# A change to a kernel

A Trainium2 kernel in Tile for eight cores. Each change is traced through the code before it is run; then its result is given, and at the end why.

## The inputs

From the reference program:

~~~python
kernel_name = 'mk_seq_postln_d2_jaxref_r8_84590e'
~~~

The reference program's inputs, by name, type and shape, before any split over the cores:

~~~text
L0_attn_x: bfloat16 [4, 1024, 128]
L0_attn_wq: bfloat16 [128, 1024]
L0_attn_wk_down: bfloat16 [128, 64]
L0_attn_wv_down: bfloat16 [128, 64]
L0_attn_wk_up: bfloat16 [32, 128]
L0_attn_wv_up: bfloat16 [32, 128]
L0_attn_wo: bfloat16 [1024, 128]
L0_ffn_rhs: bfloat16 [128, 128]
L1_attn_W_KQV: bfloat16 [384, 128]
L1_attn_W_O: bfloat16 [128, 128]
L1_ffn_W1: bfloat16 [512, 128]
L1_ffn_b1: bfloat16 [512]
L1_ffn_W2: bfloat16 [128, 512]
L1_ffn_b2: bfloat16 [128]
~~~

## The kernel

This version passes the check below. Parts that the changes do not touch are left out, as marked.

~~~python
import numpy as np
import concourse.bass as bass
import concourse.tile as tile
from concourse import mybir
from concourse.libnrt import (
    TRN2_NUM_CORES_PER_NODE,
    PhysicalAddress,
    get_dma_mask_from_physical,
    logical_to_physical_core_id,
)
BF = mybir.dt.bfloat16
F32 = mybir.dt.float32
ACTF = mybir.ActivationFunctionType
ALU = mybir.AluOpType
AX = mybir.AxisListType
ENG = mybir.EngineType
NODE = TRN2_NUM_CORES_PER_NODE
EPS = 1e-5
FC = 1
MAGIC = 12582912.0
GROUPS = [list(range(8))]
def input_shard_spec():
    return {}
def _phys_of(node_parity):
    return [logical_to_physical_core_id(lg, node_parity, trn_type="TRN2") for lg in range(NODE)]
def _bits(mask):
    return [e for e in range(16) if mask >> e & 1]
def _tables():
# ... lines 29 to 34 left out
    mask[0] = np.concatenate([np.tile(own, (1, 2)), np.tile(strict, (1, 2))], axis=0)
    mask[1] = np.concatenate([np.tile(own, (1, 2)), np.tile(own, (1, 2))], axis=0)
# ... lines 37 to 40 left out
    fr = np.tile(fr, (16, 1))
# ... lines 42 to 48 left out
PE_WARM, PE_WARM_AT = 0.62, 12500
LAT = {
# ... lines 51 to 54 left out
class Op:
    def __init__(self, eng, dur, fn, deps, acq, rel, ready, bias):
        self.eng, self.dur, self.fn, self.acq, self.rel, self.ready, self.bias = eng, dur, fn, acq, rel, ready, bias
        self.alts, self.cold = None, False
        if isinstance(eng, dict):
            self.alts, self.eng = eng, next(iter(eng))
            self.dur = eng[self.eng]
        self.deps = [d if isinstance(d, tuple) else (d, None) for d in deps if d is not None]
        self.users = []
        self.rank = None
class Hold:
    def __init__(self, kind):
        self.kinds = (kind,) if isinstance(kind, str) else kind
        self.kind, self.slot, self.left = None, None, 0
class Planner:
    def __init__(self, slots):
        self.ops = []
        self.bias, self.cold = 0, False
        self.slots = {k: list(range(n)) for k, n in slots.items()}
    def op(self, eng, dur, fn, *deps, acq=None, rel=None, ready=0):
        o = Op(eng, dur, fn, deps, acq, rel, ready, self.bias)
        o.cold = self.cold
        if rel is not None:
            rel.left += 1
        for d, _ in o.deps:
            d.users.append(o)
        self.ops.append(o)
        return o
    def lat(self, d, o, extra):
        return LAT[(d.eng, o.eng)] if extra is None else extra
    def pick(self, hold):
        for n, k in enumerate(hold.kinds):
            if len(self.slots[k]) > n:
                return k
        return None
    def run(self):
        for o in reversed(self.ops):
            best = 0
            for u in o.users:
                for d, e in u.deps:
                    if d is o:
                        best = max(best, u.rank + self.lat(o, u, e))
            o.rank = best + (int(o.dur * PE_WARM) if o.eng == "PE" and not o.cold else o.dur)
        free = {}
        waiting = {}
        for eng in ("PE", "DVE", "POOL", "ACT"):
            waiting[eng] = [o for o in self.ops if eng == o.eng or (o.alts and eng in o.alts)]
            free[eng] = 0
        for o in self.ops:
            o.end = None
        t, left = 0, len(self.ops)
        releases = []
        while left:
            progressed = False
            nxt = []
            for r in list(releases):
# ... lines 111 to 118 left out
            for eng, lst in waiting.items():
# ... lines 120 to 133 left out
                if cand:
                    o = max(cand, key=lambda c: c.rank + c.bias)
                    for l in waiting.values():
                        if o in l:
# ... lines 138 to 155 left out
            if not progressed:
                t = min(n for n in nxt if n > t)
def kernel(tc: tile.TileContext, ins: dict, outs: list) -> None:
    nc = tc.nc
# ... lines 160 to 167 left out
    def pool(**kw):
        g = tc.tile_pool(**kw)
        pools.append(g)
        return g.__enter__()
    K = pool(name="konst", bufs=1)
    W = pool(name="work", bufs=4)
    PP = pool(name="probs", bufs=6)
    PS = pool(name="psum", bufs=1, space=bass.MemoryType.PSUM)
    s_tiles = [PS.tile([128, 2, 512], F32, tag=f"S{i}", name=f"S{i}") for i in range(3)]
    acc_t = PS.tile([128, 512], F32, tag="acc", name="acc")
    mt_t = PS.tile([128, 512], F32, tag="mt", name="mt")
    V, A, G, T = nc.vector, nc.scalar, nc.gpsimd, nc.tensor
    def as_bf(ap):
        return ap.bitcast(BF)
    def acopy(dst, src):
        A.activation(dst, src, ACTF.Copy)
    def mm(o, l, r, start=True, stop=True, skip=False):
        T.matmul(o, lhsT=l, rhs=r, start=start, stop=stop, skip_group_check=skip)
    pid_s = nc.sync.partition_id()
    par_s, bat_s = pid_s % 2, pid_s // 2
    x = ins["L0_attn_x"]
    xk = K.tile([128, 8, 128], BF, name="xk")
    xv = x.rearrange("b (kb r two) d -> b two r kb d", two=2, r=64)
    ident = K.tile([128, 128], BF, name="ident")
    wq = K.tile([128, 1024], BF, name="wq")
    wku = K.tile([32, 128], BF, name="wku")
    wvu = K.tile([32, 128], BF, name="wvu")
    wkd = K.tile([128, 64], BF, name="wkd")
    wvd = K.tile([128, 64], BF, name="wvd")
    xres = K.tile([128, 4, 128], BF, name="xres")
    wo = K.tile([128, 8, 128], BF, name="wo")
    rhs = K.tile([128, 128], BF, name="rhs")
    wkqv = K.tile([128, 3, 128], BF, name="wkqv")
    wo1 = K.tile([128, 128], BF, name="wo1")
    w1 = K.tile([128, 4, 128], BF, name="w1")
    w2 = K.tile([128, 512], BF, name="w2")
    b1r = K.tile([4, 128], BF, name="b1r")
    bsel = K.tile([4, 4, 128], BF, name="bsel")
    b1T = K.tile([128, 4], F32, name="b1T")
    b2 = K.tile([1, 128], BF, name="b2")
    maskt = K.tile([128, 128], BF, name="maskt")
    csT = K.tile([128, 2, 2, 4, 128], BF, name="csT")
    qself = K.tile([128, 4], BF, name="qself")
    warm = K.tile([1, 2], F32, name="warm")
# ... lines 212 to 219 left out
    nc.sync.dma_start(out=xk[64:128, 2:8], in_=xv[bass.ds(bat_s, 1), bass.ds(1 - par_s, 1), :, 2:8, :])
    G.memset(ident[:], 1.0)
    G.affine_select(
        out=ident[:], in_=ident[:], pattern=[[1, 128]], compare_op=ALU.is_equal, fill=0.0, base=0, channel_multiplier=-1
    )
    G.dma_start(out=wku[:], in_=ins["L0_attn_wk_up"][:, :])
# ... lines 226 to 234 left out
    for half, dyn in ((0, par_s), (1, 1 - par_s)):
        nc.sync.dma_start(out=csT[:, half], in_=t_cs[bass.ds(dyn, 1), :, :, :, :])
    nc.sync.dma_start(out=w1[:], in_=ins["L1_ffn_W1"].rearrange("(b f) e -> f b e", b=4))
    nc.sync.dma_start(out=w2[:], in_=ins["L1_ffn_W2"][:, :])
    nc.sync.dma_start(out=b1r[:], in_=ins["L1_ffn_b1"].rearrange("(b f) -> b f", b=4))
    nc.sync.dma_start(out=bsel[:], in_=t_bsel[:, :, :])
    nc.sync.dma_start(out=b2[:], in_=ins["L1_ffn_b2"].unsqueeze(0))
    pd = [K.tile([128, 2, 2, 256], BF, name=f"pd{i}") for i in range(4)]
    v0 = K.tile([128, 8, 2, 33], BF, name="v0")
    v1 = K.tile([128, 8, 16, 9], BF, name="v1")
    neghalf = K.tile([128, 1], F32, name="neghalf")
    ones_f = K.tile([128, 128], F32, name="ones_f")
    ones_b = K.tile([1, 128], BF, name="ones_b")
    ones_c = K.tile([128, 1], BF, name="ones_c")
    x2T = K.tile([128, 4, 2, 128], BF, name="x2T")
    every = [K.tile([128, 8, 128 if c != FC else 130], BF, name=f"every{c}") for c in range(4)]
    recs = K.tile([128, 96], F32, name="recs")
    safe = K.tile([128, 2, 96], F32, name="safe")
    flagf = K.tile([1, 1], F32, name="flagf")
    flag = K.tile([1, 1], mybir.dt.int32, name="flag")
# ... lines 255 to 258 left out
    G.memset(ones_f[:], 1.0)
    G.memset(ones_b[:], 1.0)
    G.memset(ones_c[:], 1.0)
    G.memset(v1[:, :, :, 8:9], 1.0)
    for t in every:
        V.memset(t[:], 0.0)
    P = Planner({"S": 3, "mt": 1})
    op = P.op
    def copy_op(n, dst, src, *deps, alts=("DVE", "ACT"), **kw):
        durs = {"DVE": 65 + n, "ACT": 52 + 0.833 * n}
        def f(eng):
            (V.tensor_copy if eng == "DVE" else acopy)(dst() if callable(dst) else dst, src())
        return op({e: int(durs[e]) for e in alts}, 0, f, *deps, **kw)
    def M():
        h = P.current
        return mt_t if h is None or h.kind == "mt" else s_tiles[h.slot][:, 0, :]
    def S(h):
        return s_tiles[h.slot]
    xT = K.tile([128, 8, 2, 64], BF, name="xT")
    wkuT = K.tile([128, 32], BF, name="wkuT")
    wqT = [K.tile([128, 4, 128], BF, name=f"wqT{i}") for i in range(2)]
    wqk = K.tile([128, 4, 2, 2, 32], BF, name="wqk")
    wkd4 = K.tile([128, 2, 2, 32], BF, name="wkd4")
# ... lines 282 to 285 left out
    def f():
        for h in range(8):
            T.transpose(as_bf((acc_t if h < 4 else S(hq)[:, 0, :])[:, 64 * (h % 4) : 64 * (h % 4) + 64]), wq[:, h * 128 : (h + 1) * 128], ident[:])
    o_wqT = op("PE", 856, f, acq=hq, ready=3150)
    hk = Hold("mt")
    o_kuT = op("PE", 107, lambda: T.transpose(as_bf(mt_t[:, 0:16]), wku[:], ident[0:32, 0:32]), acq=hk, ready=3300)
    c_kuT = op("DVE", 85, lambda: V.tensor_copy(wkuT[:], as_bf(mt_t[:, 0:16])), o_kuT, rel=hk)
    c_wq0 = op("DVE", 331, lambda: V.tensor_copy(wqT[0][:].rearrange("p a b -> p (a b)"), as_bf(acc_t[:, 0:256])), o_wqT)
    c_wq1 = op("ACT", 478, lambda: acopy(wqT[1][:].rearrange("p a b -> p (a b)"), as_bf(S(hq)[:, 0, 0:256])), o_wqT, rel=hq)
    hx0 = Hold("S")
    def f():
        for i in range(2):
            T.transpose(as_bf(S(hx0)[:, 0, 64 * i : 64 * i + 64]), xk[:, i, :], ident[:])
    o_x0 = op("PE", 214, f, acq=hx0, ready=4650)
    c_x0 = op("DVE", 198, lambda: V.tensor_copy(xT[:, 0:2].rearrange("p a h r -> p (a h r)"), as_bf(S(hx0)[:, 0, 0:128])), o_x0, rel=hx0)
    hqk = Hold("S")
    def f():
        for h in range(8):
            for i in range(2):
                mm((acc_t if i == 0 else S(hqk)[:, 0, :])[:, 32 * h : 32 * h + 32], wqT[h // 4][:, h % 4, :], wkuT[:])
    o_qk = op("PE", 432, f, c_wq0, c_wq1, c_kuT, acq=hqk)
    def qk_src(i):
        return (acc_t if i == 0 else S(hqk)[:, 0, :])[:, 0:256].rearrange("p (g j l) -> p j g l", g=2, l=32)
# ... lines 309 to 311 left out
    def f():
        for i in range(6):
            T.transpose(as_bf(S(hx1)[:, 0, 64 * i : 64 * i + 64]), xk[:, 2 + i, :], ident[:])
    o_x1 = op("PE", 642, f, acq=hx1, ready=6200)
    c_x1 = [
# ... lines 317 to 322 left out
    k0 = K.tile([128, 2, 1024], BF, name="k0")
    V.memset(k0[:], 0.0)
    q0 = K.tile([128, 4, 4, 128], BF, name="q0")
# ... lines 326 to 329 left out
        def b1_():
            return mt_t if c == 0 else S(h1)[:, 0, :]
        def f():
            t = b1_()
            mm(t[:, 0:256], wkd4[:].rearrange("p g u l -> p (g u l)"), xT[:, 2 * c : 2 * c + 2].rearrange("p a h r -> p (a h r)"))
            for i in range(2):
                mm(t[:, 256 + 64 * i : 320 + 64 * i], xT[:, 2 * c + i].rearrange("p h r -> p (h r)"), wvd[:])
# ... lines 337 to 355 left out
        )
        def q_bank(j2):
            return acc_t if c == 0 and j2 == 0 else S(h2)[:, j2, :]
        def f():
            for j in range(4):
                mm(
                    q_bank(j // 2)[:, 128 * (j % 2) : 128 * (j % 2) + 128],
                    wqk[:, j].rearrange("p g u l -> p (g u l)"),
                    xT[:, 2 * c : 2 * c + 2, 0, :],
                )
        o = op("PE", 428, f, *xdep, c_qk0, c_qk1, acq=h2)
        if c == 0:
            Q0[c] = [
                copy_op(
                    256, q0[:, c, 2 * j2 : 2 * j2 + 2].rearrange("p j r -> p (j r)"), lambda j2=j2: q_bank(j2)[:, 0:256], o,
                    rel=h2 if j2 else None, alts=(("DVE", "ACT")[j2],),
                )
                for j2 in range(2)
            ]
        else:
            Q0[c] = [
                copy_op(512, q0[:, c].rearrange("p (a j) r -> p a (j r)", a=2), lambda: S(h2)[:, :, 0:256], o, rel=h2)
            ]
    for c in range(4):
        proj0(c)
    wvo = K.tile([128, 2, 128], BF, name="wvo")
    rhsq = K.tile([128, 128], BF, name="rhsq")
    rsc_b = K.tile([128, 128], F32, name="rsc_b")
    wvuT = K.tile([128, 32], BF, name="wvuT")
    rT = K.tile([128, 128], BF, name="rT")
    def vop(dur, fn, *deps, **kw):
        return op("DVE", dur, fn, *deps, **kw)
    def quantize_ops(src, dep, n, wd):
        am = W.tile([128, 1], F32, tag="am" + n, name="am")
        sc = W.tile([128, 1], F32, tag="sc" + n, name="sc")
        ri = W.tile([128, 1], F32, tag="ri" + n, name="ri")
        y = W.tile([128, 128], F32, tag="qy" + n, name="qy")
        q = W.tile([128, 128], BF, tag="qq" + n, name="qq")
        o = vop(202, lambda: V.tensor_reduce(am[:], src, axis=AX.X, op=ALU.max, apply_absolute_value=True), dep)
        o = osc = vop(69, lambda: V.tensor_scalar(sc[:], am[:], 1e-12, 1.0 / 127.0, op0=ALU.max, op1=ALU.mult), o)
        o = vop(75, lambda: V.reciprocal(ri[:], sc[:]), o)
        o = vop(196, lambda: V.tensor_scalar(y[:], src, ri[:, 0:1], MAGIC, op0=ALU.mult, op1=ALU.add), o)
        o = vop(135, lambda: V.tensor_scalar(y[:], y[:], MAGIC + 127.0, MAGIC - 127.0, op0=ALU.min, op1=ALU.max), o)
        o = op(
            {"DVE": 135, "POOL": 230}, 0,
            lambda eng: (V if eng == "DVE" else G).tensor_scalar(q[:], y[:], MAGIC, None, op0=ALU.subtract), o,
        )
        return o, osc, sc, q
    hA = Hold("S")
    def f():
        T.transpose(as_bf(S(hA)[:, 0, 0:16]), wvu[:], ident[0:32, 0:32])
        T.transpose(as_bf(S(hA)[:, 0, 64:128]), rhs[:], ident[:])
    o = op("PE", 134, f, acq=hA, ready=5400)
    c_vu = copy_op(32, wvuT[:], lambda: as_bf(S(hA)[:, 0, 0:16]), o, rel=hA)
    c_rT = copy_op(128, rT[:], lambda: as_bf(S(hA)[:, 0, 64:128]), o, rel=hA)
    o_rq, o_rsc, rsc, rq = quantize_ops(rT[:], c_rT, "r", 0)
    dg = K.tile([128, 128], F32, name="dg")
    o_dg = op("POOL", 400, lambda: G.tensor_scalar(dg[:], ident[:], rsc[:, 0:1], None, op0=ALU.mult), o_rsc)
    hB = Hold("S")
    def f():
        for g in range(2):
            for h in range(4):
                mm(S(hB)[32 * h : 32 * h + 32, 0, 128 * g : 128 * g + 128], wvuT[:], wo[:, 4 * g + h, :], skip=True)
    o = op("PE", 323, f, c_vu, acq=hB, ready=8000)
    c_wvo = copy_op(256, wvo[:].rearrange("p g d -> p (g d)"), lambda: S(hB)[:, 0, 0:256], o, rel=hB)
    hC = Hold("S")
    def f():
        T.transpose(as_bf(S(hC)[:, 0, 0:64]), rq[:], ident[:])
        mm(S(hC)[:, 0, 128:256], ones_f[:], dg[:])
    o = op("PE", 533, f, o_rq, o_dg, acq=hC)
    c_rq = copy_op(128, rhsq[:], lambda: as_bf(S(hC)[:, 0, 0:64]), o, rel=hC)
    c_rsc = copy_op(128, rsc_b[:], lambda: S(hC)[:, 0, 128:256], o, rel=hC)
    qsel_b = K.tile([128, 4, 128], BF, name="qsel_b")
    o_qs = op(
        "POOL", 900, lambda: G.tensor_copy(qsel_b[:], qself[:].unsqueeze(2).to_broadcast([128, 4, 128])), ready=9000
    )
    wT1 = K.tile([128, 5, 128], BF, name="wT1")
    wo1T = K.tile([128, 128], BF, name="wo1T")
    hD = Hold("S")
    def f():
        for i in range(4):
            T.transpose(as_bf(S(hD)[:, 0, 64 * i : 64 * i + 64]), wkqv[:, i, :] if i < 3 else wo1[:], ident[:])
    o = op("PE", 428, f, acq=hD, ready=9000)
    c_wT = copy_op(
        384, wT1[:, 0:5:2, :], lambda: as_bf(S(hD)[:, 0, 0:192]).rearrange("p (a b) -> p a b", b=128), o, rel=hD
    )
    c_wo1 = copy_op(128, wo1T[:], lambda: as_bf(S(hD)[:, 0, 192:256]), o, rel=hD)
    c_rot = None
    for i in range(2):
        d2 = wT1[:, 2 * i + 1, :].rearrange("p (a two) -> p a two", two=2)
        s2 = wT1[:, 2 * i, :].rearrange("p (a two) -> p a two", two=2)
        o = op("POOL", 332, lambda d2=d2, s2=s2: G.tensor_scalar(d2[:, :, 0], s2[:, :, 1], -1.0, None, op0=ALU.mult), c_wT)
        c_rot = op("POOL", 176, lambda d2=d2, s2=s2: G.tensor_copy(d2[:, :, 1], s2[:, :, 0]), (o, 0), (c_rot, 0) if c_rot else None)
    w1T = K.tile([128, 4, 128], BF, name="w1T")
    w2T = K.tile([128, 4, 128], BF, name="w2T")
    c_ffw = {}
    def ternary(key, src, dst, rdy):
        n = key
        rs = K.tile([128, 1], F32, name="rs" + n)
        th = K.tile([128, 3], F32, name="th" + n)
        lo = K.tile([128, 512], BF, name="lo" + n)
        hi = K.tile([128, 512], BF, name="hi" + n)
        wt = K.tile([128, 512], BF, name="wt" + n)
        o = vop(602, lambda: V.tensor_reduce(rs[:], src, axis=AX.X, op=ALU.add, apply_absolute_value=True), ready=rdy)
        h = Hold(("mt", "S"))
        o = op("PE", 60, lambda: mm(M()[:, 0:1], ones_f[:], rs[:]), o, acq=h)
        o = vop(69, lambda: V.tensor_scalar(th[:, 0:1], M()[:, 0:1], 1.0 / 65536.0, 1e-8, op0=ALU.mult, op1=ALU.max), o, rel=h)
        o1 = vop(69, lambda: V.tensor_scalar(th[:, 1:2], th[:, 0:1], -0.5, None, op0=ALU.mult), o)
        o2 = vop(69, lambda: V.tensor_scalar(th[:, 2:3], th[:, 0:1], 0.5, None, op0=ALU.mult), o)
        o1 = vop(263, lambda: V.tensor_scalar(lo[:], src, th[:, 1:2], None, op0=ALU.is_lt), o1)
        o2 = vop(263, lambda: V.tensor_scalar(hi[:], src, th[:, 2:3], None, op0=ALU.is_gt), o2)
        o = vop(335, lambda: V.tensor_tensor(wt[:], hi[:], lo[:], op=ALU.subtract), o1, o2)
        h = Hold(("mt", "S"))
        def f():
            for i in range(4):
                T.transpose(as_bf(M()[:, 64 * i : 64 * i + 64]), wt[:, i * 128 : (i + 1) * 128], ident[:])
        o = op("PE", 428, f, o, acq=h)
        c_ffw[key] = vop(331, lambda: V.tensor_copy(dst[:].rearrange("p a b -> p (a b)"), as_bf(M()[:, 0:256])), o, rel=h)
    P.bias = 10000
    hb1 = Hold(("mt", "S"))
    o = op("PE", 60, lambda: T.transpose(as_bf(M()[:, 0:2]), b1r[:], ident[0:4, 0:4]), acq=hb1, ready=12500)
    c_b1 = op("DVE", 70, lambda: V.tensor_copy(b1T[:], as_bf(M()[:, 0:2])), o, rel=hb1)
    ternary("w1", w1[:].rearrange("p a b -> p (a b)"), w1T, 40000)
    ternary("w2", w2[:], w2T, 40000)
    P.bias = 0
    def layernorm_ops(src, dst, dep, n, psum=False, rel=None):
        st = W.tile([128, 6], F32, tag="st" + n, name="st")
        mv = W.tile([128, 2], F32, tag="mv" + n, name="mv")
        rs = W.tile([128, 1], F32, tag="rs" + n, name="rs")
        o = vop(202, lambda: V.bn_stats(st[:], src()), dep)
        o = vop(75, lambda: V.bn_aggr(mv[:], st[:]), o)
        def f():
            G.tensor_scalar(rs[:], mv[:, 1:2], EPS, None, op0=ALU.add)
            G.tensor_tensor(rs[:], rs[:], neghalf[:], op=ALU.pow)
        o = op("POOL", 790, f, o)
        return vop(
            319 if psum else 196,
            lambda: V.tensor_scalar(dst, src(), mv[:, 0:1], rs[:, 0:1], op0=ALU.subtract, op1=ALU.mult),
            o, rel=rel,
        )
    def copy_through_psum(pe_dur, pe_fn, deps, n, dst, src, bf=True):
        h = Hold(("mt", "S"))
        o = op("PE", pe_dur, pe_fn, *deps, acq=h)
        def f(eng):
            (V.tensor_copy if eng == "DVE" else acopy)(dst, src())
        return op({"DVE": int(65 + n * (0.52 if bf else 1.04)), "ACT": int(52 + 0.833 * n)}, 0, f, o, rel=h)
    def through_psum(pe_dur, pe_fn, deps, dve_dur, dve_fn, ready=0):
        h = Hold(("mt", "S"))
        o = op("PE", pe_dur, pe_fn, *deps, acq=h, ready=ready)
        return vop(dve_dur, dve_fn, o, rel=h)
    k1 = K.tile([128, 4, 8, 2, 64], BF, name="k1")
    o_k1z = [op("POOL", 900, lambda t=t: G.memset(k1[:, t], 0.0)) for t in range(4)]
    q1 = K.tile([128, 4, 4, 128], BF, name="q1")
    x2 = [K.tile([128, 128], BF, name=f"x2_{c}") for c in range(4)]
    x3b = [K.tile([128, 128], BF, name=f"x3b_{c}") for c in range(4)]
    x3T = K.tile([128, 4, 128], BF, name="x3T")
    yo = [K.tile([128, 128 if c != FC else 132], BF, name=f"yo{c}") for c in range(4)]
    K1, Q1, V1, X3T = [None] * 4, [None] * 4, [None] * 4, [None] * 4
    same = _phys_of(0) == _phys_of(1)
    n_arms = NODE if same else 4 * NODE
    def arm_target(arm, r):
        ph = _phys_of(arm.node_id_4 & 1)[arm.logical - arm.logical % 8 + r]
        pa = PhysicalAddress.from_phys(ph)
        return pa, get_dma_mask_from_physical(arm.pa.phys, ph)
    def xchg_x2(c):
        for arm in tc.SwitchCoreId([ENG.Pool], n=n_arms):
            pa, mask = arm_target(arm, (arm.logical % 8) ^ 1)
            eng = _bits(mask)[:16]
            cc.remote_dma(
                x2T[:, c, 1, :], x2T[:, c, 0, :], remote_sem=cc.sems[c], pid=pa.pnc, routing_id=pa.rid,
                dma_engine_mask=sum(1 << e for e in eng),
            )
            cc.wait_inc(cc.sems[c], len(eng), acquire=[x2T[:, c, 1, :]])
    def yo_part(c, parity):
        return yo[c][:] if c != FC else yo[c][:, 2 * parity : 2 * parity + 130]
    def send_out(c):
        for arm in tc.SwitchCoreId([ENG.Pool], n=n_arms):
            rank = arm.logical % 8
            if rank == 0:
                G.tensor_copy(every[c][:, 0, :], yo_part(c, 0))
                if c > 0:
                    cc.wait_inc(cc.sems[3 + c], 28 if c == 1 else 14, acquire=[every[i][:] for i in ((0, 1) if c == 1 else (c,))])
            else:
                pa, mask = arm_target(arm, 0)
                eng = _bits(mask)
                eng = [eng[(2 * rank) % len(eng)], eng[(2 * rank + 1) % len(eng)]]
                cc.remote_dma(
                    every[c][:, rank, :], yo_part(c, rank % 2), remote_sem=cc.sems[4 if c < 2 else 3 + c], pid=pa.pnc,
                    routing_id=pa.rid, dma_engine_mask=sum(1 << e for e in eng), local_sem=cc.sems[7],
                )
                cc.wait_inc(cc.sems[7], 2, acquire_for_writing=[yo[c][:]], block_collective=c == 3)
        if c == 0:
            return
        if c == 1:
            store(0)
        store(c)
    def store(c):
        ov = out.rearrange("b (c r p) d -> c r b (p d)", c=4, p=2)
        ev = every[c][:].rearrange("q (b p) d -> q b (p d)", p=2)
        nc.sync.dma_start(out=ov[c], in_=ev if c != FC else ev[:, :, 2:258], cond=pid_s == 0)
    def tail0_math(on, dep, res, x2_dst):
        onf = on[:].rearrange("p h l -> p (h l)")
        oT = W.tile([128, 2, 128], BF, tag="oT", name="oT")
        r1 = W.tile([128, 128], F32, tag="r1", name="r1")
        x1 = W.tile([128, 128], F32, tag="x1", name="x1")
        qT = W.tile([128, 128], BF, tag="qT", name="qT")
        f0 = W.tile([128, 128], F32, tag="f0", name="f0")
        def f():
            for i in range(2):
                T.transpose(as_bf(M()[:, 64 * i : 64 * i + 64]), onf[:, i * 128 : (i + 1) * 128], ident[:])
        o = copy_through_psum(214, f, [dep], 256, oT[:].rearrange("p a b -> p (a b)"), lambda: as_bf(M()[:, 0:128]))
        def f():
            for i in range(2):
                mm(M()[:, 0:128], oT[:, i, :], wvo[:, i, :], start=i == 0, stop=i == 1)
        o = through_psum(214, f, [o, c_wvo], 202, lambda: V.tensor_tensor(r1[:], M()[:, 0:128], res, op=ALU.add))
        ox1 = layernorm_ops(lambda: r1[:], x1[:], o, "a")
        o, _, sc, q = quantize_ops(x1[:], ox1, "l", 0)
        o = copy_through_psum(
            107, lambda: T.transpose(as_bf(M()[:, 0:64]), q[:], ident[:]), [o], 128, qT[:], lambda: as_bf(M()[:, 0:64])
        )
        o = through_psum(
            107, lambda: mm(M()[:, 0:128], qT[:], rhsq[:]), [o, c_rq],
            263, lambda: V.scalar_tensor_tensor(f0[:], M()[:, 0:128], sc[:, 0:1], rsc_b[:], op0=ALU.mult, op1=ALU.mult),
        )
        o = vop(202, lambda: V.tensor_tensor(f0[:], f0[:], x1[:], op=ALU.add), o, c_rsc)
        return layernorm_ops(lambda: f0[:], x2_dst, o, "b")
    def tail0(c, on, dep):
        o = tail0_math(on, dep, xres[:, c, :], x2[c][:])
        o = copy_through_psum(
            107, lambda: T.transpose(as_bf(M()[:, 0:64]), x2[c][:], ident[:]), [o], 128, x2T[:, c, 0, :], lambda: as_bf(M()[:, 0:64])
        )
        ox = op("POOL", 300, lambda: xchg_x2(c), o)
        qa = W.tile([128, 128], BF, tag="qa", name="qa")
        qb = W.tile([128, 128], BF, tag="qb", name="qb")
        qs_ = W.tile([128, 128], BF, tag="qs", name="qs")
        h = Hold(("mt", "S"))
        def f():
            for i in range(2):
                mm(M()[:, i * 128 : (i + 1) * 128], wT1[:, 2 + i, :], x2T[:, c, 0, :])
        o = op("PE", 214, f, o, c_rot, acq=h)
        oa = vop(202, lambda: V.tensor_tensor(qa[:], M()[:, 0:128], csT[:, 0, 0, c, :], op=ALU.mult), o, rel=h)
        ob = vop(202, lambda: V.tensor_tensor(qb[:], M()[:, 128:256], csT[:, 0, 1, c, :], op=ALU.mult), o, rel=h)
        o = vop(135, lambda: V.tensor_tensor(qs_[:], qa[:], qb[:], op=ALU.add), oa, ob, o_qs)
        Q1[c] = [
            vop(
                335,
                lambda: V.tensor_tensor(
                    q1[:, c],
                    qs_[:].unsqueeze(1).to_broadcast([128, 4, 128]),
                    qsel_b[:],
                    op=ALU.mult,
                ),
                o,
            )
        ]
        ta = W.tile([128, 2, 128], BF, tag="ta", name="ta")
        tb = W.tile([128, 2, 128], BF, tag="tb", name="tb")
        hk = Hold(("mt", "S"))
        def f():
            for i in range(2):
                mm(M()[:, i * 256 : (i + 1) * 256], wT1[:, i, :], x2T[:, c].rearrange("p h r -> p (h r)"))
        o = op("PE", 427, f, (ox, 2000), c_rot, acq=hk)
        oa = vop(335, lambda: V.tensor_tensor(ta[:], M()[:, 0:256].rearrange("p (h r) -> p h r", h=2), csT[:, :, 0, c, :], op=ALU.mult), o, rel=hk)
        ob = vop(335, lambda: V.tensor_tensor(tb[:], M()[:, 256:512].rearrange("p (h r) -> p h r", h=2), csT[:, :, 1, c, :], op=ALU.mult), o, rel=hk)
        K1[c] = [
            op(
                {"DVE": 202, "POOL": 480},
                0,
                lambda eng, t=t: (V if eng == "DVE" else G).tensor_tensor(
                    k1[32 * t : 32 * t + 32, t, 2 * c : 2 * c + 2].rearrange("p k h r -> p h k r"),
                    ta[32 * t : 32 * t + 32].rearrange("p h (k r) -> p h k r", k=2),
                    tb[32 * t : 32 * t + 32].rearrange("p h (k r) -> p h k r", k=2),
                    op=ALU.add,
                ),
                oa, ob, o_k1z[t],
            )
            for t in range(4)
        ]
        def f():
            for i in range(2):
                for h_ in range(2):
                    mm(
                        M()[64 * h_ : 64 * h_ + 64, i * 128 : (i + 1) * 128],
                        x2T[:, c, h_, 64 * i : 64 * i + 64], wT1[:, 4, :], skip=True,
                    )
        V1[c] = copy_through_psum(
            428, f, [(ox, 2000), c_wT], 256, v1[:, 2 * c : 2 * c + 2, :, 0:8],
            lambda: M()[:, 0:256].rearrange("p (a h d) -> p a h d", a=2, h=16), bf=False,
        )
    def tail1a_math(on, dep, x2_, x3b_, x3T_):
        aT = W.tile([128, 128], BF, tag="aT", name="aT")
        r3 = W.tile([128, 128], F32, tag="r3", name="r3")
        o = through_psum(
            107, lambda: T.transpose(as_bf(M()[:, 0:64]), on[:].rearrange("p h d -> p (h d)"), ident[:]), [dep],
            131, lambda: V.tensor_copy(aT[:], as_bf(M()[:, 0:64])),
        )
        o = through_psum(
            107, lambda: mm(M()[:, 0:128], aT[:], wo1T[:]), [o, c_wo1],
            202, lambda: V.tensor_tensor(r3[:], M()[:, 0:128], x2_, op=ALU.add),
        )
        o = layernorm_ops(lambda: r3[:], x3b_, o, "c")
        return through_psum(
            107, lambda: T.transpose(as_bf(M()[:, 0:64]), x3b_, ident[:]), [o],
            131, lambda: V.tensor_copy(x3T_, as_bf(M()[:, 0:64])),
        )
    def tail1a(c, on, dep):
        X3T[c] = tail1a_math(on, dep, x2[c][:], x3b[c][:], x3T[:, c, :])
    def tail1b_math(c, x3t_done, x3b_, x3T_, yo_, last_scores, last_exp):
        g = W.tile([128, 4, 128], BF, tag="g", name="g")
        if c < 3:
            h = Hold("S")
            h_ = lambda: S(h)[:, 0, :]
            t_ = lambda: S(h)[:, 1, 0:128]
            hold1, hold2 = {"acq": h}, {}
        else:
            h = Hold("mt")
            h_ = lambda: acc_t[:, :]
            t_ = lambda: mt_t[:, 0:128]
            hold1, hold2 = {}, {"acq": h}
        if c == 3:
            o0 = op(
                "PE", 427, lambda: mm(h_(), b1r[:], bsel[:].rearrange("p b r -> p (b r)"), stop=False, skip=True),
                state["norm"],
            )
        else:
            o0 = None
        def f():
            for b in range(4):
                mm(h_()[:, 128 * b : 128 * b + 128], w1T[:, b, :], x3T_, start=c < 3, skip=True)
        o1 = op("PE", 428, f, x3t_done, o0, c_ffw["w1"], (last_scores, 0) if last_scores else None, **hold1)
        def f():
            mm(t_(), ident[:], x3b_, stop=False)
            mm(t_(), ones_b[:], b2[:], start=False, stop=False)
        o2 = op("PE", 214, f, o1, **hold2)
        gs = []
        parts = ((0, 1, 2, 3),) if c < 3 else ((0, 1), (2, 3))
        for bs in parts:
            def f(bs=bs):
                if c == 3:
                    A.activation(
                        g[:, bs[0] : bs[-1] + 1, :].rearrange("p b r -> p (b r)"), h_()[:, 128 * bs[0] : 128 * bs[-1] + 128], ACTF.Gelu
                    )
                    return
                for b in bs:
                    A.activation(g[:, b, :], h_()[:, 128 * b : 128 * b + 128], ACTF.Gelu, bias=b1T[:, b : b + 1])
            gs.append(op("ACT", 265 if c == 3 else 1004 + (1283 if c == 0 else 0), f, o1, last_exp, c_b1))
        for bs, o in zip(parts, gs):
            def f(bs=bs):
                for b in bs:
                    mm(t_(), g[:, b, :], w2T[:, b, :], start=False, stop=b == 3)
            o = o2 = op("PE", 107 * len(bs), f, o, (o2, 0), c_ffw["w2"])
        return layernorm_ops(t_, yo_, o, "d", psum=True, rel=h)
    def tail1b(c, last_scores, last_exp):
        return tail1b_math(c, X3T[c], x3b[c][:], x3T[:, c, :], yo[c][:] if c != FC else yo[c][:, 2:130], last_scores, last_exp)
    pd_use, pf_use = [None] * 4, [None] * 6
    counts = {"pd": 0, "pf": 0}
    state = {"sc": None, "exp": None}
    def batch(layer, c, jobs, diag, acc):
        h = Hold("S")
        box = {}
        def f_sc(i):
            s = S(h)
            kT, heads, q, vs = jobs[i][:4]
            if diag:
                sv = s[:, i, 0:384].rearrange("p (u w) -> p u w", u=2)
                mm(sv[:, :, 0:128], ident[:], maskt[:].unsqueeze(1).to_broadcast([128, 2, 128]), stop=False, skip=True)
                for kb, lo, hi, o0, o1 in ((2 * c + 1, 64, 128, 0, 64), (2 * c, 0, 128, 64, 192)):
                    mm(sv[:, :, o0:o1], kT(kb), q[:, :, lo:hi], start=False, stop=kb == 2 * c, skip=True)
            else:
                mm(s[:, i, :].rearrange("p (u w) -> p u w", u=4), kT(jobs[i][4]), q)
        kdeps = [d for ds in (K0 if layer == 0 else K1)[: c + 1] for d in ds]
        qdeps = (Q0 if layer == 0 else Q1)[c]
        vdeps = (V0 if layer == 0 else V1)[: c + 1]
        o_sc = op(
            "PE", 528 if diag else 424, lambda: f_sc(0), *kdeps, *qdeps, (state["sc"], 0) if state["sc"] else None, acq=h
        )
        o_sc = op("PE", 528 if diag else 424, lambda: f_sc(1), (o_sc, 0))
        state["sc"] = o_sc
        scale = 128.0**-0.5 if layer == 0 else 8.0**-0.5
        if diag:
            n = counts["pd"]
            counts["pd"] += 1
            p = pd[n % 4]
            prev = pd_use[n % 4]
            def f_exp():
                A.activation(p[:, :, :, 64:256], S(h)[:, :, 0:384].rearrange("p i (u w) -> p i u w", u=2), ACTF.Exp, scale=scale)
            o_exp = op("ACT", 691, f_exp, o_sc, (state["exp"], 0) if state["exp"] else None, prev, rel=h)
            o_p = o_exp
        else:
            n = counts["pf"]
            counts["pf"] += 1
            p = PP.tile([128, 2, 4, 128], BF, tag="pf", name="pf")
            prev = pf_use[n % 6]
            def f_exp():
                A.activation(p[:].rearrange("p i u w -> p i (u w)"), S(h)[:], ACTF.Exp, scale=scale)
            o_p = o_exp = op("ACT", 904, f_exp, o_sc, (state["exp"], 0) if state["exp"] else None, prev, rel=h)
        state["exp"] = o_exp
        def f_pv():
            todo = []
            for i, job in enumerate(jobs):
                for u, hd in enumerate(job[1]):
                    if diag:
                        todo.append((hd, p[:, i, u, 0:128], job[3](hd, 2 * c + 1)))
                        todo.append((hd, p[:, i, u, 128:256], job[3](hd, 2 * c)))
                    else:
                        todo.append((hd, p[:, i, u, :], job[3](hd, job[4])))
            for n_, (hd, l, r) in enumerate(todo):
                acc["left"] -= 1
                mm(acc["ap"][:, hd, :], l, r, start=not acc["started"], stop=acc["left"] == 0, skip=True)
                acc["started"] = True
        acc["left"] += 4 * len(jobs) if not diag else 2 * sum(len(j[1]) for j in jobs)
        o_pv = op("PE", 424 if not diag else 240, f_pv, o_p, *vdeps, acc["after"])
        if diag:
            pd_use[n % 4] = o_pv
        else:
            pf_use[n % 6] = o_pv
        acc["pvs"].append(o_pv)
    prev_norm = None
    for layer in range(2):
        nh, l = ((8, 33), (16, 9))[layer]
        for c in range(4):
            ap = acc_t[:, 0 : nh * l].rearrange("p (h l) -> p h l", l=l)
            acc = {"ap": ap, "started": False, "left": 0, "after": prev_norm, "pvs": []}
            if layer == 0:
                kT = lambda g: (lambda kb: k0[:, g, kb * 128 : (kb + 1) * 128])
                vs = lambda h, kb: v0[:, kb, h // 4, :]
                for g in range(2):
                    batch(0, c, [
                        (kT(g), [4 * g + 2 * up, 4 * g + 2 * up + 1], q0[:, c, 2 * up : 2 * up + 2, :], vs) for up in range(2)
                    ], True, acc)
                for kp in range(c):
                    for g in range(2):
                        batch(0, c, [
                            (kT(g), range(4 * g, 4 * g + 4), q0[:, c, :, :], vs, 2 * kp + i)
                            for i in range(2)
                        ], False, acc)
            else:
                kT = lambda t: (lambda kb: k1[:, t, kb].rearrange("p h r -> p (h r)"))
                vs = lambda h, kb: v1[:, kb, h, :]
                for pr in range(2):
                    for up in range(2):
                        batch(1, c, [
                            (kT(t), [4 * t + 2 * up, 4 * t + 2 * up + 1], q1[:, c, 2 * up : 2 * up + 2, :], vs)
                            for t in (2 * pr, 2 * pr + 1)
                        ], True, acc)
                for kb in range(2 * c):
                    for pr in range(2):
                        batch(1, c, [
                            (kT(t), range(4 * t, 4 * t + 4), q1[:, c, :, :], vs, kb) for t in (2 * pr, 2 * pr + 1)
                        ], False, acc)
            r0_ = 32 * layer + nh * c
            rec = recs[:, r0_ : r0_ + nh].unsqueeze(2)
            on = W.tile([128, nh, l - 1], BF, tag=f"on{layer}", name="on")
            o = vop((115, 165)[layer], lambda ap=ap, rec=rec, l=l: V.reciprocal(rec, ap[:, :, l - 1 : l]), *acc["pvs"])
            prev_norm = vop(
                (335, 202)[layer],
                lambda ap=ap, rec=rec, on=on, l=l, nh=nh: V.tensor_tensor(
                    on[:], ap[:, :, 0 : l - 1], rec.to_broadcast([128, nh, l - 1]), op=ALU.mult
                ),
                o,
            )
            last_rec, state["norm"] = o, prev_norm
            P.bias = 30000 if layer == 0 else 14000 if c < 3 else 0
            P.cold = layer == 1 and c == 3
            (tail0, tail1a)[layer](c, on, prev_norm)
            P.bias = 0
    outs_ = []
    for c in range(4):
        P.bias = -3000 if c < 3 else 0
        outs_.append(tail1b(c, state["sc"], state["exp"]))
    P.bias = -3000
    o = vop(120, lambda: V.tensor_scalar(safe[:, 0], recs[:], 2.0**-40, None, op0=ALU.is_ge), last_rec)
    o = vop(165, lambda: V.scalar_tensor_tensor(safe[:, 1], recs[:], 2.0**40, safe[:, 0], op0=ALU.is_le, op1=ALU.mult), o)
    o = vop(165, lambda: V.tensor_reduce(safe[:, 0, 0:1], safe[:, 1], axis=AX.X, op=ALU.min), o)
    o_safe = vop(
        69, lambda: V.tensor_scalar(yo[FC][:].rearrange("p (a f) -> p a f", f=2)[:, 0:66:65], safe[:, 0, 0:1].unsqueeze(1).to_broadcast([128, 2, 2]), -1.0, 1.0, op0=ALU.mult, op1=ALU.add), o
    )
    P.bias = 0
    for c in range(4):
        op("POOL", 550, lambda c=c: send_out(c), outs_[c], *([o_safe] if c == FC else []))
    with tc.collective(replica_groups=GROUPS, sems=8, shared_outs=[x2T[:, :, 1, :]] + [e[:] for e in every]) as cc:
        with tc.manual_schedule(engines={ENG.PE, ENG.Activation, ENG.DVE, ENG.Pool}):
            P.run()
    mm(mt_t[0:1, 0:8], ones_c[:], every[FC][:].rearrange("q (b p) d -> q b (p d)", p=2)[:, :, 0:260:259])
    V.tensor_reduce(flagf[:], mt_t[0:1, 0:8], axis=AX.X, op=ALU.add)
    V.tensor_copy(flag[:], flagf[:])
    unsafe = nc.values_load(flag[0:1, 0:1], min_val=0, max_val=1024)
    P.current = None
    def run_now(eng, dur, fn, *deps, acq=None, rel=None, ready=0):
        if acq is not None:
            acq.slot = 2
        fn("DVE") if isinstance(eng, dict) else fn()
    keypos = K.tile([128, 1024], F32, name="keypos")
    qpos = K.tile([128, 8], F32, name="qpos")
    neg = K.tile([128, 1024], F32, name="neg")
    sx = K.tile([128, 8, 128], BF, name="sx")
    sxT = K.tile([128, 1024], BF, name="sxT")
    sk0 = K.tile([32, 2, 1024], BF, name="sk0")
    sv0 = K.tile([128, 8, 64], BF, name="sv0")
    sq0 = K.tile([32, 8, 128], BF, name="sq0")
    sx2 = K.tile([128, 8, 128], BF, name="sx2")
    sx2T = K.tile([128, 1024], BF, name="sx2T")
    csn = K.tile([8, 2, 1024], BF, name="csn")
    sk1 = K.tile([8, 16, 1024], BF, name="sk1")
    sq1 = K.tile([8, 16, 128], BF, name="sq1")
    sv1 = K.tile([128, 8, 128], BF, name="sv1")
    sta = K.tile([8, 512], BF, name="sta")
    stb = K.tile([8, 512], BF, name="stb")
    ssc = K.tile([128, 1024], F32, name="ssc")
    spr = K.tile([128, 1024], BF, name="spr")
    spT = K.tile([128, 1024], BF, name="spT")
    smx = K.tile([128, 1], F32, name="smx")
    ssum = K.tile([128, 1], F32, name="ssum")
    son0 = K.tile([128, 8, 32], BF, name="son0")
    son1 = K.tile([128, 16, 8], BF, name="son1")
    sres = K.tile([128, 128], BF, name="sres")
    sx2c = K.tile([128, 128], BF, name="sx2c")
    sx3 = K.tile([128, 128], BF, name="sx3")
    sx3T = K.tile([128, 128], BF, name="sx3T")
    syo = K.tile([128, 128], BF, name="syo")
    def transposes(dst, src):
        for i in range(8):
            T.transpose(as_bf(s_tiles[2][:, 0, 64 * i : 64 * i + 64]), src(i), ident[:])
        V.tensor_copy(dst, as_bf(s_tiles[2][:, 0, :]))
    def softmax_head(n, q, k, v, scale, dst):
# ... lines 881 to 894 left out
    def causal(qt):
        V.tensor_scalar(neg[:], keypos[:], qpos[:, bass.ds(qt, 1)], -3e38, op0=ALU.is_gt, op1=ALU.mult)
    with tc.If(unsafe > 0, preferred_fallthrough_block=False):
        op = run_now
        G.iota(keypos[:], pattern=[[1, 1024]], base=0, channel_multiplier=0, allow_small_or_imprecise_dtypes=True)
# ... lines 900 to 963 left out
~~~

## The check

Each version is built for the chip and then run in the instruction-level simulator with its race detector on. The run must end, and the outputs must be finite and agree with the reference within bounds. A version can fail by a data race, a semaphore race, a deadlock, NaN or inf, wrong values, a read of memory that it has not written, or a refusal by the build. The simulator fills memory that was never written with NaN and refuses most reads of bytes that still belong to an earlier tile. Tile gives a tile its slot at its first write; tiles of one tag take their slots in the order in which the code first writes them, while other ready work may be reordered; a deadlock over slots is found when the kernel is built.

## Change 1, to the kernel above

~~~diff
--- before.py
+++ after.py
@@ -538,7 +538,6 @@
             else:
                 pa, mask = arm_target(arm, 0)
                 eng = _bits(mask)
-                eng = [eng[(2 * rank) % len(eng)], eng[(2 * rank + 1) % len(eng)]]
                 cc.remote_dma(
                     every[c][:, rank, :], yo_part(c, rank % 2), remote_sem=cc.sems[4 if c < 2 else 3 + c], pid=pa.pnc,
                     routing_id=pa.rid, dma_engine_mask=sum(1 << e for e in eng), local_sem=cc.sems[7],
@@ -679,14 +678,18 @@
             )
         else:
             o0 = None
+        def f_res():
+            mm(t_(), ident[:], x3b_, stop=False)
+            mm(t_(), ones_b[:], b2[:], start=False, stop=False)
         def f():
             for b in range(4):
                 mm(h_()[:, 128 * b : 128 * b + 128], w1T[:, b, :], x3T_, start=c < 3, skip=True)
-        o1 = op("PE", 428, f, x3t_done, o0, c_ffw["w1"], (last_scores, 0) if last_scores else None, **hold1)
-        def f():
-            mm(t_(), ident[:], x3b_, stop=False)
-            mm(t_(), ones_b[:], b2[:], start=False, stop=False)
-        o2 = op("PE", 214, f, o1, **hold2)
+            if c < 3:
+                f_res()
+        o1 = op(
+            "PE", 428 + (214 if c < 3 else 0), f, x3t_done, o0, c_ffw["w1"], (last_scores, 0) if last_scores else None, **hold1
+        )
+        o2 = op("PE", 214, f_res, o1, **hold2) if c == 3 else o1
         gs = []
         parts = ((0, 1, 2, 3),) if c < 3 else ((0, 1), (2, 3))
         for bs in parts:
~~~

### Trace

1. Hunk 1, in `send_out`, deletes `eng = [eng[(2 * rank) % len(eng)], eng[(2 * rank + 1) % len(eng)]]`. It alters the engine list that feeds `dma_engine_mask` for sends from ranks 1 to 7 into `every[c][:, rank, :]`, and touches `remote_sem` (`cc.sems[4]` for c 0 and 1, `[5]`, `[6]`) and `local_sem=cc.sems[7]`. Hunk 2, in `tail1b_math`, moves the two residual matmuls into `f_res`. For c < 3 they run inside `o1`, and `o2` becomes `o1`; for c = 3 they stay a separate op. It touches the `S` slot banks, `acc_t` and `mt_t`. No shape or pool tag changes.

2. Hunk 1, engine count. After `eng = _bits(mask)` the list is now every set bit of the mask from `get_dma_mask_from_physical`, below 16. Before, it had exactly two entries, chosen with `% len(eng)` from rank 1 (indices 2, 3) to rank 7 (14, 15). That indexing spreads ranks over a longer list, so the mask is evidently wider than two. The mask's exact width is not printed.

3. How many increments does one remote DMA make? In `xchg_x2` the same call uses `eng = _bits(mask)[:16]` and then `cc.wait_inc(cc.sems[c], len(eng), acquire=...)`, so the receiver counts one per engine of the mask. The Trainium skill's DMA page agrees in kind: each participating engine posts its own +1 after its own data, and an intermediate value does not tell which bytes have landed.

4. Old totals. Rank 0 at c = 1 waits for 28 on `sems[4]`: 7 senders, 2 engines, 2 chunks = 28. At c = 2 and c = 3 it waits for 14 = 7 × 2 on `sems[5]` and `sems[6]`. A sender waits for 2 on `sems[7]` per chunk. All match the deleted line exactly.

5. New totals, with n engines per mask. `sems[4]` receives 14n, `sems[5]` and `sems[6]` 7n, and `sems[7]` n per chunk, while the constants 28, 14 and 2 are unchanged. For n = 16 these are 224 against 28, 112 against 14, and 16 against 2. Only n = 2 would balance, and then the deleted selection would have chosen the whole list every time.

6. First trip, sender at c = 0: `cc.remote_dma(... local_sem=cc.sems[7])` posts 16 increments, and `cc.wait_inc(cc.sems[7], 2, acquire_for_writing=[yo[c][:]])` passes after any two of them. Fourteen remain unordered with that wait. At c = 1 the next wait, two higher, can be met by leftover increments of chunk 0, so different increments can meet one wait. c = 3, with `block_collective=True`, has the same defect.

7. Rank 0, c = 1: 28 increments can come from only two senders' DMAs, or from a mixture of early engines. Then `store(0)` and `store(1)` read `every` slices whose data may still be in flight. That is a data hazard too, but it follows from the semaphore being met by the wrong increments.

8. Does something later close it? `cc.wait_inc` with `acquire` covers only the stated count, and no other printed wait on `sems[4]` to `sems[7]` exists. The final check on `every[FC]` comes after the same wait. Nothing closes it.

9. Hunk 2, PSUM for c < 3: `h_` is `S(h)[:, 0, :]` and `t_` is `S(h)[:, 1, 0:128]`, two banks of one slot. `start=True` in bank 0 clears only that bank's bits. In bank 1 the identity matmul starts, `b2` adds, and `w2T` for b = 0..3 adds with `stop=b == 3`. The order of these matmuls on the tensor engine is the same as before.

10. Hunk 2, readers and holds. Does `f_res` read `x3b_` too early? `o1` depends on `x3t_done`, whose transpose reads `x3b_`, so it is written. `acq=h` stays on `o1`, and `rel=h` is on the last layernorm op. For c = 3, `o2` still acquires `mt`. The name `f` is rebound only after `op` has taken the object. The `(o2, 0)` dependency doubles an edge to `o1` harmlessly for c < 3. This hunk holds.

11. Forecast: the residual move is sound. The widened mask leaves waits of 2, 28 and 14 against many more increments, on every schedule with more than two engines. The earliest place is the `sems[7]` wait, so a semaphore race is expected ahead of the resulting data hazard on `every`.

Verdict before the run: it fails with a semaphore race (chance of passing: 4 in 100).

### Result

The version failed with a semaphore race.

~~~text
concourse.bass_interp.WorkerRaceCondition: Worker process crashed during simulation: 2 (exit code 1), 3 (exit code 1), 4 (exit code 1), 5 (exit code 1), 6 (exit code 1), 7 (exit code 1), 8 (exit code 1)
Worker 2 raised bass_rust.SemaphoreRace: Pool (I-15140) waits for semaphore $108 collective_7_88 >= 8, which can be met by Pool (I-5753) (incremented it to 16) and also by Pool (I-8783) (incremented it to 64): on hardware the wait may pass after either.
(The other workers' errors are in this exception's `raised`, and on stderr.)
~~~

## Trying a fix

Steps 5 and 6 found it. `collective_7_88` is `cc.sems[7]`; worker 2's `>= 8` is four chunks of 2, while increments reach 16 and 64, sixteen per chunk. Announced counts must follow the masks, including rank 0's 28 and 14, summed over seven senders.

~~~diff
--- before.py
+++ after.py
@@ -535,5 +535,12 @@
                 G.tensor_copy(every[c][:, 0, :], yo_part(c, 0))
                 if c > 0:
-                    cc.wait_inc(cc.sems[3 + c], 28 if c == 1 else 14, acquire=[every[i][:] for i in ((0, 1) if c == 1 else (c,))])
+                    phys = _phys_of(arm.node_id_4 & 1)
+                    n_inc = sum(
+                        len(_bits(get_dma_mask_from_physical(phys[arm.logical + r], arm.pa.phys))) for r in range(1, 8)
+                    )
+                    cc.wait_inc(
+                        cc.sems[3 + c], 2 * n_inc if c == 1 else n_inc,
+                        acquire=[every[i][:] for i in ((0, 1) if c == 1 else (c,))],
+                    )
             else:
                 pa, mask = arm_target(arm, 0)
@@ -543,5 +550,5 @@
                     routing_id=pa.rid, dma_engine_mask=sum(1 << e for e in eng), local_sem=cc.sems[7],
                 )
-                cc.wait_inc(cc.sems[7], 2, acquire_for_writing=[yo[c][:]], block_collective=c == 3)
+                cc.wait_inc(cc.sems[7], len(eng), acquire_for_writing=[yo[c][:]], block_collective=c == 3)
         if c == 0:
             return
~~~

The last sender wait becomes 64 for worker 2, so it counts every local increment. Rank 0 counts one increment per engine of each sender's mask, doubled at c = 1 because `cc.sems[4]` serves two chunks; with sixteen engines these are 224 and 112. The risks are a limit on such a large count, and masks of unequal width, which the sum over senders and the padding at the join should cover. Chance of passing: 86 in 100.

The patched version passed the check.

The run bears out counts taken from the masks: 64 in all on `cc.sems[7]` for worker 2, and for rank 0 the sum over seven senders. It does not show hunk 2 by itself, and the patched version was not run on a chip. The patch cures the fault: the sends keep the whole mask, and nothing of the change is given up.

## Why change 1 failed

The message reports that different increments can meet one wait. An increment that a wait did not count, but that could meet it in place of one that it counted, is safe only when it is ordered after the wait or after the increments that the wait counted, and the surplus increments on `sems[7]` are ordered after neither. The one increment per engine of the mask is shown by `len(eng)` in `xchg_x2`. Before the change, the selection line kept every send at two engines, which the constants 2, 14 and 28 matched.

On a chip the same edit does harm: rank 0's `store(0)` and `store(1)` read `every` after 28 on `sems[4]`, while one sender's two sends of 16 give 32, so other ranks' slices may not have landed. The DMA page says an intermediate value does not tell which bytes have.

The trace in hindsight. The forecast was right; steps 4 and 5 decided it by setting 2, 28 and 14 against the widened mask. Step 6 is false in "passes after any two of them" at c = 0, in "Fourteen remain unordered with that wait" and in "At c = 1 the next wait, two higher": without `block_collective`, `cc.wait_inc` executes nothing there, and no later write of `yo[0]` to `yo[2]` is printed. On a sender, the waits on `sems[7]` that do execute, at c = 3 and at the end of the kernel, ask in the failing version for 8. Step 4's "A sender waits for 2 on `sems[7]` per chunk" and step 11's wait of 2 are false for the same reason, and step 11's "The earliest place is the `sems[7]` wait" rests on a wait at c = 0 that is not executed. Step 2's "evidently wider than two" was a guess about an unprinted mask; the message's 16 and 64 settle n = 16 for that worker, which supports step 5's figure of 16 against 2 per chunk. Step 7's early reads of `every` are a second fault that the patched version does not have, as its counts equal the increments.

To carry over. When a change alters the engine mask of a remote DMA, recount the increments per send on both `remote_sem` and `local_sem` against every declared count, and find which of those waits is really executed.
